# A change to a kernel

A Trainium2 kernel in Tile for eight cores. Each change is traced through the code before it is run; then its result is given, and at the end why.

## The inputs

From the reference program:

~~~python
kernel_name = 'mk_adj_resnorm_d2_adj_r2_da5f37'
~~~

The reference program's inputs, by name, type and shape, before any split over the cores:

~~~text
x: bfloat16 [6144, 128]
adj: bfloat16 [6144, 6144]
L0_gnn_u: bfloat16 [6144, 2]
L0_gnn_W1: bfloat16 [128, 128]
L0_gnn_b1: bfloat16 [128]
L0_gnn_W2: bfloat16 [128, 128]
L0_gnn_b2: bfloat16 [128]
L0_gnn_Wg: bfloat16 [256, 128]
L0_gnn_bg: bfloat16 [128]
L0_gnn_Wn: bfloat16 [128, 2]
L0_gnn_bn: bfloat16 [2]
L0_gnn_g_in: bfloat16 [128]
L0_gnn_b_in: bfloat16 [128]
L0_gnn_g_out: bfloat16 [128]
L0_gnn_b_out: bfloat16 [128]
L1_gnn_weight: bfloat16 [128, 128]
L1_gnn_bias: bfloat16 [128]
~~~

## The kernel

This version passes the check below. Lines that stand in the diff are not repeated here, as marked.

~~~python
import concourse.bass as bass
from concourse import mybir
from concourse.masks import make_identity
from concourse.kernels.custom_comms.mesh import tile_mesh_allgather_device
F32 = mybir.dt.float32
BF = mybir.dt.bfloat16
ALU = mybir.AluOpType
ACT = mybir.ActivationFunctionType
N, D, P, NCORE = 6144, 128, 128, 8
NB = N // P
# ... lines 11 to 17 stand in the diff
MAXN = 1.0 - 0.004
ZCLIP = 1.0 - 2.0 ** -23
ATMAX2 = 2.0 * 1.1334330
TINY = 1e-15
TINY2 = 1e-18
def input_shard_spec():
    rows = ("core_a", "core_b", "hbm")
    return {"adj": (rows, None), "x": (rows, None), "L0_gnn_u": (rows, None)}
def kernel(tc, ins, outs):
    nc = tc.nc
    v, s, g = nc.vector, nc.scalar, nc.gpsimd
    out = outs[0]
    x, adj = ins["x"], ins["adj"]
    def ts(o, i, s1, op0, s2=None, op1=None, eng=v):
        if op1 is None:
            eng.tensor_scalar(o, i, s1, None, op0)
        else:
# ... lines 35 to 44 stand in the diff
        def load(name, shape, ap, eng, dt=BF):
            t = cst.tile(shape, dt, name=name)
            eng.dma_start(out=t[:], in_=ap)
            return t
        col = lambda nm: ins[nm][:].rearrange("(p o) -> p o", o=1)
        row = lambda nm: ins[nm][:].partition_broadcast(P)
        SP = {mybir.EngineType.SP}
        order_sp = tc.manual_schedule(engines=SP)
        order_sp.__enter__()
        xo = load("xo", [P, NJ, D], x.rearrange("(j p) d -> p j d", p=P), nc.sync)
        wn = load("wn", [P, 2], ins["L0_gnn_Wn"][:, :], s)
        gin = load("gin", [P, 1], col("L0_gnn_g_in"), nc.sync)
        bin_ = load("bin", [P, 1], col("L0_gnn_b_in"), s)
        ub = load("ub", [P, NJ, 2], ins["L0_gnn_u"].rearrange("(j p) c -> p j c", p=P), nc.sync)
        bnb = load("bnb", [P, 2], row("L0_gnn_bn"), s)
        gB = load("gB", [P, D], row("L0_gnn_g_in"), nc.sync)
        bB = load("bB", [P, D], row("L0_gnn_b_in"), s)
        aT = [big.tile([P, NB, 2 * P], BF, name=f"aT{c}") for c in range(NJ // 2)]
        aTj = [aT[j // 2][:, :, (j % 2) * P:(j % 2 + 1) * P] for j in range(NJ)]
        anat = {}
        def load_plain(j, pieces):
            if j not in anat:
                anat[j] = nat.tile([P, N], BF, name="anat")
            for q in pieces:
# ... lines 69 to 74 stand in the diff
        wtop = cst.tile([P, 2, D], BF, name="wtop")
        wbot = cst.tile([P, 3, D], BF, name="wbot")
        brow = cst.tile([1, 3, D], BF, name="brow")
        g.dma_start(out=wtop[:, 0, :], in_=ins["L0_gnn_Wg"][0:D, :])
        g.dma_start(out=wtop[:, 1, :], in_=ins["L0_gnn_W1"][:, :])
        g.dma_start(out=wbot[:, 0, :], in_=ins["L0_gnn_Wg"][D:2 * D, :])
        g.dma_start(out=wbot[:, 2, :], in_=ins["L0_gnn_W2"][:, :])
        for i, nm in enumerate(("L0_gnn_bg", "L0_gnn_b1", "L0_gnn_b2")):
            g.dma_start(out=brow[:, i, :], in_=ins[nm][:].unsqueeze(0))
        epst = cst.tile([P, 1], F32, name="epst")
        v.memset(epst[:], LN_EPS)
        tint = cst.tile([P, 1], F32, name="tint")
        v.memset(tint[:], TINY2)
        ones = cst.tile([P, P], F32, name="ones")
        v.memset(ones[:], 1.0)
        onr = cst.tile([1, P], BF, name="onr")
        v.memset(onr[:], 1.0)
        def rstd_(o, var):
            s.activation(o, var, ACT.Ln, bias=epst[:])
            s.activation(o, o, ACT.Exp, scale=-0.5)
        def tanh_of_exp(o):
            ts(o, o, 1.0, ALU.add)
            v.reciprocal(o, o)
            ts(o, o, -2.0, ALU.mult, 1.0, ALU.add)
        wdw = cst.tile([P, 3], F32, name="wdw")
        v.tensor_tensor(wdw[:, 2:3], wn[:, 1:2], wn[:, 0:1], ALU.subtract)
        v.tensor_tensor(wdw[:, 0:1], wdw[:, 2:3], gin[:], ALU.mult)
        v.tensor_tensor(wdw[:, 1:2], wdw[:, 2:3], bin_[:], ALU.mult)
        w3t = cst.tile([P, 4], BF, name="w3t")
        rem = cst.tile([P, 2], F32, name="rem")
        v.tensor_copy(w3t[:, 0:1], wdw[:, 0:1])
        v.tensor_tensor(rem[:, 0:1], wdw[:, 0:1], w3t[:, 0:1], ALU.subtract)
        v.tensor_copy(w3t[:, 1:2], rem[:, 0:1])
        v.tensor_tensor(rem[:, 1:2], rem[:, 0:1], w3t[:, 1:2], ALU.subtract)
        v.tensor_copy(w3t[:, 2:3], rem[:, 1:2])
        uf = cst.tile([P, NJ, 2], F32, name="uf")
        ts(uf[:], ub[:], 1e-10, ALU.max, 1.0, ALU.min)
        s.activation(uf[:], uf[:], ACT.Ln)
        ts(uf[:], uf[:], 0.0, ALU.min, -1.0, ALU.mult)
        ts(uf[:], uf[:], 1e-10, ALU.add)
        s.activation(uf[:], uf[:], ACT.Ln)
        order_pe = tc.manual_schedule(engines={mybir.EngineType.PE})
        order_pe.__enter__()
        pxt = ps.tile([P, GRP, P], BF, name="pt", bufs=2)
        for j in range(NJ):
# ... lines 120 to 128 stand in the diff
                                 start=(t == 0 and j == 0), stop=(t == 2), skip_group_check=True)
        cc2 = cst.tile([P, 2], F32, name="cc2")
        bnd = cst.tile([P, 1], F32, name="bnd")
        v.tensor_tensor(bnd[:], bnb[:, 0:1], bnb[:, 1:2], ALU.subtract)
        ts(cc2[:], pc[:, 0:2], -1.0, ALU.mult)
        ngd = cst.tile([P, NJ], F32, name="ngd")
        v.tensor_tensor(ngd[:], uf[:, :, 1], uf[:, :, 0], ALU.subtract)
        ts(ngd[:], ngd[:], cc2[:, 1:2], ALU.add, bnd[:], ALU.add)
        st = cst.tile([P, NJ, 6], F32, name="st")
        mv0 = cst.tile([P, NJ, 2], F32, name="mv0")
        for j in range(NJ):
            v.bn_stats(st[:, j, :], xo[:, j, :])
        for j in range(NJ):
            v.bn_aggr(mv0[:, j, :], st[:, j, :])
        rr = cst.tile([P, NJ], F32, name="rr")
        t1 = cst.tile([P, NJ], F32, name="t1")
        gate = cst.tile([P, NJ], F32, name="gate")
        nmr = cst.tile([P, NJ], F32, name="nmr")
        rstd_(rr[:], mv0[:, :, 1])
        v.scalar_tensor_tensor(t1[:], mv0[:, :, 0], cc2[:, 0:1], pdot[:, 0:NJ], ALU.mult, ALU.add)
        v.scalar_tensor_tensor(nmr[:], mv0[:, :, 0], -1.0, rr[:], ALU.mult, ALU.mult)
        v.tensor_tensor(t1[:], t1[:], rr[:], ALU.mult)
        v.tensor_tensor(gate[:], t1[:], ngd[:], ALU.is_gt)
        xn = cst.tile([P, NJ, D], BF, name="xn")
        xg = cst.tile([P, NJ, D], BF, name="xg")
        gx = cst.tile([P, NJ, D], BF, name="gx")
        H = NJ // 2
        fl = lambda t: t[:].rearrange("p a d -> p (a d)")
        xga = [big.tile([P, NCORE, H, D], BF, name=f"xga{h}") for h in range(2)]
        bc = lambda t: t[:].unsqueeze(1).to_broadcast([P, H, D])
        block = tc.collective(replica_groups=GROUPS, shared_outs=[xga[0][:], xga[1][:]], sems=2)
        cc = block.__enter__()
        def gather(cc, sem, o, i):
            inc = cc.remote_dma_broadcast_einops(o, i, remote_sem=sem, repeat="R p f -> S p R f")
            cc.wait_inc(sem, inc, acquire=[o])
        for h in range(2):
            hs = slice(h * H, (h + 1) * H)
            for j in range(h * H, (h + 1) * H):
                if j % H == 2:
                    s.activation(xn[:, j, :], xo[:, j, :], ACT.Identity, scale=rr[:, j:j + 1], bias=nmr[:, j:j + 1])
                else:
                    ts(xn[:, j, :], xo[:, j, :], mv0[:, j, 0:1], ALU.subtract, rr[:, j:j + 1], ALU.mult)
            v.tensor_tensor(xn[:, hs, :], xn[:, hs, :], bc(gB), ALU.mult)
            v.tensor_tensor(xn[:, hs, :], xn[:, hs, :], bc(bB), ALU.add)
            for j in range(h * H, (h + 1) * H):
                if j % H == 2:
                    s.activation(xg[:, j, :], xn[:, j, :], ACT.Copy, scale=gate[:, j:j + 1])
                else:
                    ts(xg[:, j, :], xn[:, j, :], gate[:, j:j + 1], ALU.mult)
# ... lines 178 to 188 stand in the diff
        hbias = load("hbias", [P, D], row("L1_gnn_bias"), nc.sync)
# ... lines 190 to 196 stand in the diff
        ncopy = [0]
        def ptrans(j, qs=range(NB // GRP), on=None):
            for q in qs:
                pt = ps.tile([P, GRP, P], BF, name="pt", bufs=2)
                for k in range(GRP):
                    b = q * GRP + k
                    nc.tensor.transpose(pt[:, k, :], anat[j][:, b * P:(b + 1) * P], idb[:])
                o = aTj[j][:, q * GRP:(q + 1) * GRP, :]
                if on is s or (on is None and ncopy[0] % 5 in (1, 3)):
                    s.copy(o, pt[:])
                else:
                    v.tensor_copy(o, pt[:])
                ncopy[0] += 1
        v.tensor_copy(gx[:], gate[:].unsqueeze(2).to_broadcast([P, NJ, D]))
        v1T = cst.tile([P, NJ, P], BF, name="v1T")
        gT = cst.tile([P, NJ, P], BF, name="gT")
        def own_transposes():
            for src, dst in ((xn, v1T), (gx, gT)):
                pt = ps.tile([P, GRP, P], BF, name="pt", bufs=2)
# ... lines 216 to 229 stand in the diff
        v.tensor_tensor(brow[:, 1, :], brow[:, 1, :], brow[:, 2, :], ALU.subtract)
        junk = cst.tile([P, D], F32, name="junk")
        hc = cst.tile([P, 8], F32, name="hc")
        s.activation(junk[:], hbias[:], ACT.Square, accum_out=hc[:, 0:1])
        s.activation(hc[:, 1:2], hc[:, 0:1], ACT.Ln, bias=tint[:])
        s.activation(hc[:, 2:3], hc[:, 1:2], ACT.Exp, scale=0.5)
        s.activation(hc[:, 3:4], hc[:, 1:2], ACT.Exp, scale=-0.5)
        ts(hc[:, 2:3], hc[:, 2:3], 40.0, ALU.min)
        s.activation(hc[:, 2:3], hc[:, 2:3], ACT.Exp, scale=2.0)
        tanh_of_exp(hc[:, 2:3])
        v.scalar_tensor_tensor(hc[:, 4:5], hc[:, 2:3], MAXN, hc[:, 3:4], ALU.min, ALU.mult)
        hb = cst.tile([P, D], F32, name="hb")
        ts(hb[:], hbias[:], hc[:, 4:5], ALU.mult)
        v.tensor_tensor(hc[:, 5:6], hc[:, 4:5], hc[:, 4:5], ALU.mult)
        v.tensor_tensor(hc[:, 5:6], hc[:, 5:6], hc[:, 0:1], ALU.mult)
        y2 = hc[:, 5:6]
        ts(hc[:, 6:7], y2, 1.0, ALU.add)
        y21 = hc[:, 6:7]
        hbc = cst.tile([P, 1], BF, name="hbc")
        ts(hbc[:], hbcol[:], hc[:, 4:5], ALU.mult)
        wx = cst.tile([P, 130], BF, name="wx")
        neg1 = cst.tile([P, P], BF, name="neg1")
        v.memset(neg1[:], -1.0)
        wsb = cst.tile([P, D + 1], F32, name="wsb")
        x1 = [cst.tile([P, 2, D], BF, name=f"x1_{c}") for c in range(NJ // 2)]
        xta = [big.tile([P, NCORE, D], BF, name=f"xta{j}") for j in range(NJ)]
        oa = [big.tile([P, NCORE, 2, D], BF, name=f"oa{c}") for c in range(NJ // 2)]
# ... lines 257 to 409 stand in the diff
                    pS[i] = pS[pr, "bank"][:, 0, :]
# ... lines 411 to 513 stand in the diff
~~~

## The check

Each version is built for the chip and then run in the instruction-level simulator with its race detector on. The run must end, and the outputs must be finite and agree with the reference within bounds. A version can fail by a data race, a semaphore race, a deadlock, NaN or inf, wrong values, a read of memory that it has not written, or a refusal by the build. The simulator fills memory that was never written with NaN and refuses most reads of bytes that still belong to an earlier tile. Tile gives a tile its slot at its first write; tiles of one tag take their slots in the order in which the code first writes them, while other ready work may be reordered; a deadlock over slots is found when the kernel is built.

## Change 1, to the kernel above

~~~diff
--- before.py
+++ after.py
@@ -11,7 +11,7 @@
 ROWS = N // NCORE
 NJ = ROWS // P
 GROUPS = [list(range(NCORE))]
-MODES = "PPPTTT"
+MODES = "PPTTTT"
 PIECE = 16
 GRP = 8
 LN_EPS = 1e-5
@@ -35,10 +35,10 @@
             eng.tensor_scalar(o, i, s1, s2, op0, op1)
     with (
         tc.sbuf_pool(name="big", bufs=1) as big,
-        tc.sbuf_pool(name="nat", bufs=4) as nat,
+        tc.sbuf_pool(name="nat", bufs=2) as nat,
         tc.sbuf_pool(name="cst", bufs=1) as cst,
-        tc.sbuf_pool(name="wk", bufs=2) as wk,
-        tc.sbuf_pool(name="sm", bufs=3) as sm,
+        tc.sbuf_pool(name="wk", bufs=3) as wk,
+        tc.sbuf_pool(name="sm", bufs=6) as sm,
         tc.psum_pool(name="ps", bufs=1) as ps,
     ):
         s.preload_act_table_set("natural_log_exp_and_others")
@@ -69,6 +69,7 @@
                 c0, c1 = q * PIECE * P, (q + 1) * PIECE * P
                 nc.sync.dma_start(out=anat[j][:, c0:c1], in_=adj[j * P:(j + 1) * P, c0:c1])
         load_plain(0, range(3))
+        load_plain(1, range(1))
         order_sp.__exit__(None, None, None)
         idb = cst.tile([P, P], BF, name="idb")
         make_identity(nc, idb[:])
@@ -120,9 +121,9 @@
             nc.tensor.transpose(pxt[:, j, :], xo[:, j, :], idb[:])
         xT = cst.tile([P, NJ, P], BF, name="xT")
         s.copy(xT[:], pxt[:, 0:NJ, :])
-        pc = ps.tile([P, 2, 512], F32, name="E3")[:, 0, :]
+        pc = ps.tile([P, 512], F32, name="E3a")[:]
         nc.tensor.matmul(pc[:, 0:2], ones[:], wdw[:, 0:2], start=True, stop=True)
-        pdot = ps.tile([P, 512], F32, name="mx")[:]
+        pdot = ps.tile([P, 512], F32, name="E3b")[:]
         for j in range(NJ):
             for t in range(3):
                 nc.tensor.matmul(pdot[:, j:j + 1], xT[:, j, :], w3t[:, t:t + 1],
@@ -178,11 +179,10 @@
             gather(cc, cc.sems[h], xga[h][:].rearrange("p r j d -> p r (j d)"),
                    xg[:, hs, :].rearrange("p j d -> p (j d)"))
         block.__exit__(None, None, None)
-        anat[1] = nat.tile([P, N], BF, name="anat")
-        v.tensor_copy(anat[1][:, 0:1], xg[:, NJ - 1, 0:1])
+        v.tensor_copy(anat[1][:, PIECE * P:PIECE * P + 1], xg[:, NJ - 1, 0:1])
         order_sp = tc.manual_schedule(engines=SP)
         order_sp.__enter__()
-        load_plain(1, range(3))
+        load_plain(1, [1, 2])
         w3 = load("w3", [P, D], ins["L1_gnn_weight"][:, :], nc.sync)
         goutb = load("goutb", [P, D], row("L0_gnn_g_out"), nc.sync)
         boutb = load("boutb", [P, D], row("L0_gnn_b_out"), nc.sync)
@@ -190,7 +190,8 @@
         hbcol = load("hbcol", [P, 1], col("L1_gnn_bias"), nc.sync)
         for j in range(2, NJ):
             if MODES[j] == "T":
-                nc.sync.dma_start_transpose(out=aTj[j], in_=adj[j * P:(j + 1) * P, :])
+                for b0, b1 in ([(0, NB // 2), (NB // 2, NB)] if j == NJ - 1 else [(0, NB)]):
+                    nc.sync.dma_start_transpose(out=aTj[j][:, b0:b1, :], in_=adj[j * P:(j + 1) * P, b0 * P:b1 * P])
             else:
                 load_plain(j, range(3))
         order_sp.__exit__(None, None, None)
@@ -216,14 +217,6 @@
                 for j in range(NJ):
                     nc.tensor.transpose(pt[:, j, :], src[:, j, :], idb[:])
                 s.copy(dst[:], pt[:, 0:NJ, :])
-            pw = ps.tile([P, GRP, P], BF, name="pt", bufs=2)
-            nc.tensor.transpose(pw[:, 0, :], w3[:], idb[:])
-            v.tensor_copy(wx[:, 0:D], pw[:, 0, :])
-            pv = ps.tile([P, 2, 512], F32, name="E3")[:, 0, :]
-            nc.tensor.matmul(pv[:, 0:1], w3[:], hbc[:], start=True, stop=True)
-            v.tensor_copy(wx[:, D:D + 1], pv[:, 0:1])
-            nc.tensor.matmul(pv[:, 2:D + 3], neg1[:], wx[:, 0:D + 1], start=True, stop=True, skip_group_check=True)
-            v.tensor_copy(wsb[:], pv[:, 2:D + 3])
         xbo = cst.tile([P, NJ, D], F32, name="xbo")
         v.tensor_tensor(xbo[:], xo[:], boutb[:].unsqueeze(1).to_broadcast([P, NJ, D]), ALU.add)
         ts(wbot[:, 1, :], wbot[:, 2, :], -1.0, ALU.mult)
@@ -257,153 +250,317 @@
         block = tc.collective(replica_groups=GROUPS, sems=2 * NJ,
                               shared_outs=[t[:] for t in xta] + [t[:] for t in oa])
         cc = block.__enter__()
-        def meanvar(t, r, n):
-            b6 = sm.tile([P, 2, 6], F32, name="b6")
-            mv = sm.tile([P, 2, 2], F32, name="mv")
-            for k in range(n):
-                v.bn_stats(b6[:, k, :], t[:, k, :])
-                v.bn_aggr(mv[:, k, :], b6[:, k, :])
-            rstd_(r, mv[:, 0:n, 1])
-            return mv
         KO = [(h, R, j) for h in range(2) for R in range(NCORE) for j in range(H)]
+        KR = [(h, R, j) for R in range(NCORE) for h in range(2) for j in range(H)]
         pVt = {}
         def aggregate(j, bs=range(NB)):
             if j not in pVt:
                 pair = ps.tile([P, 2, P], F32, name="V")
                 pVt[j], pVt[j + 1] = pair[:, 0, :], pair[:, 1, :]
             for b in bs:
-                h, R, jj = KO[b]
+                h, R, jj = KO[b] if j < 2 else KR[b]
                 nc.tensor.matmul(pVt[j], xga[h][:, R, jj, :], aTj[j][:, R * NJ + h * H + jj, :],
                                  start=(b == 0), stop=(b == NB - 1), skip_group_check=True)
-        def chain(tiles, alone=None):
+        def op(eng, cost, dep=True, after=0.0):
+            return ("op", eng, cost, dep, after)
+        oD = lambda cost, dep=True: op("D", cost, dep)
+        oA = lambda cost, dep=True: op("A", cost, dep)
+        oE = lambda cost, dep=True, after=0.0: op("E", cost, dep, after)
+        oG = lambda cost, dep=True: op("G", cost, dep)
+        LAT = {"D": 0.13, "A": 0.14, "E": 0.12, "G": 0.13}
+        MARK = {}
+        def merge(strands, t0):
+            free = dict.fromkeys(LAT, t0)
+            live = []
+            def spawn(gen, t, rank):
+                th = {"g": gen, "ready": t, "prev": t, "rank": rank, "next": None}
+                live.append(th)
+                step(th)
+            def step(th):
+                th["next"] = next(th["g"], ("end",))
+                settle(th)
+            def settle(th):
+                while True:
+                    nx = th["next"]
+                    if nx[0] == "wait":
+                        if nx[1] not in MARK:
+                            return
+                        th["ready"] = max(th["ready"], MARK[nx[1]])
+                        th["prev"] = th["ready"]
+                    elif nx[0] == "set":
+                        MARK[nx[1]] = th["ready"] + nx[2]
+                    elif nx[0] == "spawn":
+                        spawn(nx[1], th["ready"], th["rank"] + nx[2])
+                    else:
+                        return
+                    th["next"] = next(th["g"], ("end",))
+            for rank, gen in strands:
+                spawn(gen, t0, rank)
+            while live:
+                for th in live:
+                    settle(th)
+                live[:] = [th for th in live if th["next"][0] != "end"]
+                best = None
+                for th in live:
+                    if th["next"][0] != "op":
+                        continue
+                    _, eng, cost, dep, after = th["next"]
+                    t = max(free[eng], th["ready"] if dep else th["prev"], after)
+                    if best is None or (t, th["rank"]) < best[0]:
+                        best = ((t, th["rank"]), th)
+                if best is None:
+                    assert not live, [th["next"] for th in live]
+                    break
+                (t, _), th = best
+                _, eng, cost, dep, after = th["next"]
+                free[eng] = t + cost
+                if dep:
+                    th["prev"] = t
+                th["ready"] = max(th["ready"], t + cost + LAT[eng])
+                step(th)
+        tt = v.tensor_tensor
+        stt = v.scalar_tensor_tensor
+        act = s.activation
+        mm = lambda o, l, r, **k: nc.tensor.matmul(o, l, r, skip_group_check=True, **k)
+        def stats(t, n, mv):
+            b6 = sm.tile([P, 2, 6], F32, name="b6")
+            for k in range(n):
+                yield oD(.2, k == 0)
+                v.bn_stats(b6[:, k, :], t[:, k, :])
+            for k in range(n):
+                yield oD(.075, k == 0)
+                v.bn_aggr(mv[:, k, :], b6[:, k, :])
+        def weights():
+            pw = ps.tile([P, GRP, P], BF, name="pt", bufs=2)
+            yield oE(.1)
+            nc.tensor.transpose(pw[:, 0, :], w3[:], idb[:])
+            yield oD(.14)
+            v.tensor_copy(wx[:, 0:D], pw[:, 0, :])
+            pv = ps.tile([P, 2, 256], F32, name="mx")[:, 0, :]
+            yield oE(.05)
+            mm(pv[:, 0:1], w3[:], hbc[:], start=True, stop=True)
+            yield oD(.07)
+            v.tensor_copy(wx[:, D:D + 1], pv[:, 0:1])
+            yield oE(.1)
+            mm(pv[:, 2:D + 3], neg1[:], wx[:, 0:D + 1], start=True, stop=True)
+            yield oD(.2)
+            v.tensor_copy(wsb[:], pv[:, 2:D + 3])
+            yield ("set", "wx", 0)
+        def chain(tiles, tags, go):
             n = len(tiles)
             j0 = tiles[0]
-            mm = lambda o, l, r, **k: nc.tensor.matmul(o, l, r, skip_group_check=True, **k)
-            W = lambda nm, dt=F32, **k: wk.tile([P, 2, D], dt, name=nm, **k)[:, 0:n, :]
+            ks = list(enumerate(tiles))
+            W = lambda nm, dt=F32, **kw: wk.tile([P, 2, D], dt, name=nm, **kw)[:, 0:n, :]
+            if go:
+                yield ("wait", go)
+            pE = []
+            for k, j in ks:
+                yield oE(.6)
+                pE.append(ps.tile([P, 512], F32, name=tags[k])[:])
+                mm(pE[k][:, 0:384], onr[:], fl(brow), start=True, stop=False)
+                mm(pE[k][:, 0:256], v1T[:, j, :], fl(wtop), start=False, stop=False)
+                mm(pE[k][:, 256:384], idb[:], xo[:, j, :], start=False, stop=False)
+            yield ("wait", f"V{tiles[-1]}")
             v2T = W("v2T", BF)
-            if alone == "pt":
-                pE = ps.tile([P, 512], F32, name="pt", bufs=2)[:].unsqueeze(1)
-            else:
-                pE = ps.tile([P, 2, 512], F32, name="E3")[:, 0:n, :]
-            for k, j in enumerate(tiles):
-                mm(pE[:, k, 0:384], onr[:], fl(brow), start=True, stop=False)
-                mm(pE[:, k, 0:256], v1T[:, j, :], fl(wtop), start=False, stop=False)
-                mm(pE[:, k, 256:384], idb[:], xo[:, j, :], start=False, stop=False)
-            yield
-            for k, j in enumerate(tiles):
-                v.tensor_tensor(v2T[:, k, :], pVt[j], gT[:, j, :], ALU.mult)
-                mm(pE[:, k, 0:384], v2T[:, k, :], fl(wbot), start=False, stop=True)
+            for k, j in ks:
+                yield oD(.2, k == 0)
+                tt(v2T[:, k, :], pVt[j], gT[:, j, :], ALU.mult)
+            yield ("set", f"v2T{j0}", 0)
+            for k, j in ks:
+                yield oE(.2, k == 0)
+                mm(pE[k][:, 0:384], v2T[:, k, :], fl(wbot), start=False, stop=True)
             e = W("e")
-            s.activation(e, pE[:, :, 0:128], ACT.Exp, scale=-1.0)
+            for k, j in ks:
+                yield oA(.16, k == 0)
+                act(e[:, k, :], pE[k][:, 0:128], ACT.Exp, scale=-1.0)
+            yield oD(.07 + .065 * n)
             ts(e, e, 1e18, ALU.min)
-            s.activation(e, e, ACT.Ln, bias=1.0)
-            s.activation(e, e, ACT.Exp, scale=-1.0)
+            yield oA(.1 + .1 * n)
+            act(e, e, ACT.Ln, bias=1.0)
+            yield oA(.1 + .1 * n)
+            act(e, e, ACT.Exp, scale=-1.0)
             y = W("y")
-            v.tensor_tensor(y, e, pE[:, :, 128:256], ALU.mult)
-            v.tensor_tensor(y, y, pE[:, :, 256:384], ALU.add)
+            for k, j in ks:
+                yield oD(.2, k == 0)
+                tt(y[:, k, :], e[:, k, :], pE[k][:, 128:256], ALU.mult)
+            for k, j in ks:
+                yield oD(.2, k == 0)
+                tt(y[:, k, :], y[:, k, :], pE[k][:, 256:384], ALU.add)
+            yield ("set", f"y{j0}", 0)
             q = sm.tile([P, 32, 2], F32, name="q")
             c = lambda i: q[:, i, 0:n]
-            mv = meanvar(y, c(0), n)
+            mv = sm.tile([P, 2, 2], F32, name="mv")
+            yield from stats(y, n, mv)
             yc = W("yc")
             z = W("z0", BF)
-            for k, j in enumerate(tiles):
-                v.scalar_tensor_tensor(yc[:, k, :], y[:, k, :], mv[:, k, 0:1], goutb[:], ALU.subtract, ALU.mult)
-            for k, j in enumerate(tiles):
-                v.scalar_tensor_tensor(z[:, k, :], yc[:, k, :], q[:, 0, k:k + 1], xbo[:, j, :], ALU.mult, ALU.add)
-            yield
+            yield oA(.19)
+            act(c(0), mv[:, 0:n, 1], ACT.Ln, bias=epst[:])
+            for k, j in ks:
+                yield oD(.263, False)
+                stt(yc[:, k, :], y[:, k, :], mv[:, k, 0:1], goutb[:], ALU.subtract, ALU.mult)
+            yield oA(.095, n == 1)
+            act(c(0), c(0), ACT.Exp, scale=-0.5)
+            for k, j in ks:
+                yield oD(.263, k == 0)
+                stt(z[:, k, :], yc[:, k, :], q[:, 0, k:k + 1], xbo[:, j, :], ALU.mult, ALU.add)
+            mz = sm.tile([P, 2, 2], F32, name="mz")
+            def radius():
+                yield from stats(z, n, mz)
+                yield ("set", f"mz{j0}", 0)
+                yield oA(.19)
+                act(c(1), mz[:, 0:n, 1], ACT.Ln, bias=epst[:])
+                yield oA(.19, False)
+                act(c(2), mz[:, 0:n, 1], ACT.Ln, scale=float(D), bias=tint[:])
+                yield oA(.095)
+                act(c(1), c(1), ACT.Exp, scale=-0.5)
+                yield oA(.095, False)
+                act(c(2), c(2), ACT.Exp, scale=0.5)
+                yield oD(.08)
+                tt(c(3), c(2), c(1), ALU.mult)
+                yield oD(.08, False)
+                v.reciprocal(c(19), c(2))
+                yield oD(.07)
+                ts(c(3), c(3), ZCLIP, ALU.min)
+                yield oA(.095)
+                act(c(4), c(3), ACT.Ln, bias=1.0)
+                yield oA(.095, False)
+                act(c(3), c(3), ACT.Ln, scale=-1.0, bias=1.0)
+                yield oD(.07)
+                tt(c(4), c(4), c(3), ALU.subtract)
+                yield oD(.07)
+                tt(c(4), c(4), c(19), ALU.mult)
+                yield oA(.095)
+                act(c(4), c(4), ACT.Ln)
+                yield ("set", f"u{j0}", 0)
+                x1b = W("x1b", BF)
+                for k, j in ks:
+                    yield oD(.223)
+                    ts(x1b[:, k, :], z[:, k, :], mz[:, k, 0:1], ALU.subtract, q[:, 1, k:k + 1], ALU.mult)
+                    p0 = (j % 2) * (P // 2)
+                    for h in range(2):
+                        nc.sync.dma_start(out=x1[j // 2][p0:p0 + P // 2, h, :], in_=x1b[h:P:2, k, :])
+            yield ("spawn", radius(), .1)
             pt = ps.tile([P, GRP, P], BF, name="pt", bufs=2)
-            for k in range(n):
+            for k, j in ks:
+                yield oE(.07, k == 0)
                 nc.tensor.transpose(pt[:, k, :], z[:, k, :], idb[:])
             zT = W("zT", BF)
+            yield oA(.08 + .08 * n)
             s.copy(zT, pt[:, 0:n, :])
-            mv = meanvar(z, c(1), n)
-            yield
-            if alone:
-                pM = pE[:, :, 0:256]
+            yield ("wait", "wx")
+            if n == 1:
+                pM = [pE[0][:, 0:256]]
             else:
-                pM = ps.tile([P, 2, 256], F32, name="mx")[:, 0:n, :]
+                pM = ps.tile([P, 2, 256], F32, name="mx")
+                pM = [pM[:, k, :] for k in range(n)]
             for k in range(n):
-                mm(pM[:, k, 0:D + 1], zT[:, k, :], wx[:, 0:D + 1], start=True, stop=True)
+                yield oE(.1, k == 0)
+                mm(pM[k][:, 0:D + 1], zT[:, k, :], wx[:, 0:D + 1], start=True, stop=True)
+            yield ("wait", f"mz{j0}")
             mx_ = wk.tile([P, 2, D + 1], F32, name="mx_")[:, 0:n, :]
             for k in range(n):
-                v.scalar_tensor_tensor(mx_[:, k, :], wsb[:], mv[:, k, 0:1], pM[:, k, 0:D + 1], ALU.mult, ALU.add)
+                yield oD(.264, k == 0)
+                stt(mx_[:, k, :], wsb[:], mz[:, k, 0:1], pM[k][:, 0:D + 1], ALU.mult, ALU.add)
+            yield ("set", f"mx{j0}", 0)
             mx = mx_[:, :, 0:D]
             pX = mx_[:, :, D]
-            x1b = W("x1b", BF)
-            for k, j in enumerate(tiles):
-                ts(x1b[:, k, :], z[:, k, :], mv[:, k, 0:1], ALU.subtract, q[:, 1, k:k + 1], ALU.mult)
-                p0 = (j % 2) * (P // 2)
-                for h in range(2):
-                    nc.sync.dma_start(out=x1[j // 2][p0:p0 + P // 2, h, :], in_=x1b[h:P:2, k, :])
-            tt = v.tensor_tensor
-            stt = v.scalar_tensor_tensor
-            s.activation(c(2), mv[:, 0:n, 1], ACT.Ln, scale=float(D), bias=tint[:])
-            s.activation(c(2), c(2), ACT.Exp, scale=0.5)
-            v.reciprocal(c(19), c(2))
-            tt(c(2), c(2), c(1), ALU.mult)
-            ts(c(3), c(2), ZCLIP, ALU.min)
-            s.activation(c(4), c(3), ACT.Ln, bias=1.0)
-            s.activation(c(3), c(3), ACT.Ln, scale=-1.0, bias=1.0)
-            tt(c(4), c(4), c(3), ALU.subtract)
-            tt(c(4), c(4), c(19), ALU.mult)
-            s.activation(c(4), c(4), ACT.Ln)
             jk = W("jk")
             for k in range(n):
-                s.activation(jk[:, k, :], mx[:, k, :], ACT.Square, accum_out=q[:, 5, k:k + 1])
-            s.activation(c(6), c(5), ACT.Ln, bias=tint[:])
+                yield oA(.293, k == 0)
+                act(jk[:, k, :], mx[:, k, :], ACT.Square, accum_out=q[:, 5, k:k + 1])
+            yield oA(.19)
+            act(c(6), c(5), ACT.Ln, bias=tint[:])
+            yield ("wait", f"u{j0}")
             if n == 1:
-                s.activation(c(7), c(6), ACT.Exp, scale=0.5, bias=c(4))
+                yield oA(.19)
+                act(c(7), c(6), ACT.Exp, scale=0.5, bias=c(4))
             else:
+                yield oD(.07)
                 stt(c(7), c(6), 0.5, c(4), ALU.mult, ALU.add)
-                s.activation(c(7), c(7), ACT.Exp)
-            s.activation(c(7), c(7), ACT.Exp, scale=-1.0)
-            s.activation(c(6), c(6), ACT.Exp, scale=-0.5)
+                yield oA(.095)
+                act(c(7), c(7), ACT.Exp)
+            yield oA(.095)
+            act(c(7), c(7), ACT.Exp, scale=-1.0)
+            yield oA(.095, False)
+            act(c(6), c(6), ACT.Exp, scale=-0.5)
+            yield oD(.07)
+            ts(c(7), c(7), 0.5, ALU.mult, 0.5, ALU.add)
+            yield oD(.07, False)
             stt(c(8), c(6), 2.0, pX, ALU.mult, ALU.mult)
-            ts(c(7), c(7), 0.5, ALU.mult, 0.5, ALU.add)
+            yield oD(.08)
             v.reciprocal(c(7), c(7))
+            yield oD(.07)
             ts(c(7), c(7), -1.0, ALU.add, MAXN, ALU.min)
+            yield oD(.07)
             tt(c(9), c(7), c(8), ALU.mult)
+            yield oD(.07, False)
             tt(c(10), c(7), c(7), ALU.mult)
+            yield oD(.13)
             ts(c(13), c(10), y2, ALU.mult, 1.0, ALU.add)
+            yield oD(.13, False)
+            stt(c(12), c(10), y2, c(9), ALU.add, ALU.add)
+            yield oD(.07)
             tt(c(13), c(13), c(9), ALU.add)
-            stt(c(12), c(10), y2, c(9), ALU.add, ALU.add)
+            yield oD(.07, False)
+            ts(c(12), c(12), 0.0, ALU.max)
+            yield oD(.07)
             ts(c(13), c(13), TINY, ALU.max)
+            yield oD(.08)
             v.reciprocal(c(13), c(13))
-            ts(c(11), c(9), 1.0, ALU.add)
-            ts(c(12), c(12), 0.0, ALU.max)
+            yield oD(.07)
             tt(c(12), c(12), c(13), ALU.mult)
-            s.activation(c(14), c(12), ACT.Ln, bias=tint[:])
-            ts(c(15), c(10), -1.0, ALU.mult, 1.0, ALU.add)
-            v.reciprocal(c(16), c(15))
-            stt(c(17), c(11), y2, c(7), ALU.add, ALU.mult)
-            tt(c(17), c(17), c(6), ALU.mult)
-            tt(c(17), c(17), c(16), ALU.mult)
             num = W("num")
-            for k in range(n):
-                stt(num[:, k, :], mx[:, k, :], q[:, 17, k:k + 1], hb[:], ALU.mult, ALU.add)
-            stt(c(15), c(15), 0.5, c(13), ALU.mult, ALU.mult)
-            s.activation(c(16), c(14), ACT.Exp, scale=0.5)
+            def numer():
+                yield oD(.07)
+                ts(c(15), c(10), -1.0, ALU.mult, 1.0, ALU.add)
+                yield oD(.07, False)
+                ts(c(11), c(9), 1.0, ALU.add)
+                yield oD(.08)
+                v.reciprocal(c(20), c(15))
+                yield oD(.13, False)
+                stt(c(17), c(11), y2, c(7), ALU.add, ALU.mult)
+                yield oD(.07)
+                tt(c(17), c(17), c(6), ALU.mult)
+                yield oD(.07, False)
+                stt(c(21), c(15), 0.5, c(13), ALU.mult, ALU.mult)
+                yield oD(.07)
+                tt(c(17), c(17), c(20), ALU.mult)
+                for k in range(n):
+                    yield oD(.263, k == 0)
+                    stt(num[:, k, :], mx[:, k, :], q[:, 17, k:k + 1], hb[:], ALU.mult, ALU.add)
+                yield ("set", f"num{j0}", 0)
+            yield ("spawn", numer(), .1)
+            yield oA(.19)
+            act(c(14), c(12), ACT.Ln, bias=tint[:])
+            yield oA(.095)
+            act(c(16), c(14), ACT.Exp, scale=0.5)
+            yield oA(.095, False)
+            act(c(14), c(14), ACT.Exp, scale=-0.5)
+            yield oD(.07)
             ts(c(16), c(16), MAXN, ALU.min)
-            s.activation(c(18), c(16), ACT.Ln, bias=1.0)
-            s.activation(c(16), c(16), ACT.Ln, scale=-1.0, bias=1.0)
-            s.activation(c(14), c(14), ACT.Exp, scale=-0.5)
-            tt(c(15), c(15), c(14), ALU.mult)
+            yield oA(.095)
+            act(c(18), c(16), ACT.Ln, bias=1.0)
+            yield oA(.095, False)
+            act(c(16), c(16), ACT.Ln, scale=-1.0, bias=1.0)
+            yield ("wait", f"num{j0}")
+            yield oD(.07, False)
+            tt(c(21), c(21), c(14), ALU.mult)
+            yield oD(.07)
             tt(c(18), c(18), c(16), ALU.subtract)
-            tt(c(18), c(18), c(15), ALU.mult)
-            xt = W("xt", BF, bufs=3)
-            for k, j in enumerate(tiles):
+            yield oD(.07)
+            tt(c(18), c(18), c(21), ALU.mult)
+            xt = W("xt", BF)
+            for k, j in ks:
+                yield oD(.196, k == 0)
                 ts(xt[:, k, :], num[:, k, :], q[:, 18, k:k + 1], ALU.mult)
                 gather(cc, cc.sems[j], xta[j][:], xt[:, k, :])
-            yield
+                yield ("set", f"xt{j}", 2.9)
         outv = out.rearrange("(r c p h) d -> c p r (h d)", c=NJ // 2, p=P, h=2)
         pS = {}
-        def l1(i, slots):
+        def l1(i, j):
             pr, h = divmod(i, 2)
-            first = False
             if i not in pS:
-                first = True
                 if pr < 2 and h:
-                    first = False
                     pS[i] = pS[pr, "bank"][:, 1, :]
                 elif pr < 2:
                     pS[pr, "bank"] = ps.tile([P, 2, P], F32, name="S", bufs=2)
@@ -411,103 +568,90 @@
                 elif h == 0:
                     pS[i] = ps.tile([P, P], F32, name="V")[:]
                 else:
-                    pS[i] = ps.tile([P, 512], F32, name="pt", bufs=2)[:, 0:P]
-            for j in slots:
-                for R in range(NCORE):
-                    nc.tensor.matmul(pS[i], aT[pr][:, R * NJ + j, h:2 * P:2], xta[j][:, R, :],
-                                     start=first, stop=(j == NJ - 1 and R == NCORE - 1), skip_group_check=True)
-                    first = False
-        def epi1(tiles):
+                    pS[i] = ps.tile([P, 512], F32, name="mx")[:, 0:P]
+            for R in range(NCORE):
+                mm(pS[i], aT[pr][:, R * NJ + j, h:2 * P:2], xta[j][:, R, :],
+                   start=(j == 0 and R == 0 and not (pr < 2 and h)), stop=(j == NJ - 1 and R == NCORE - 1))
+        def finish(tiles):
             n = len(tiles)
+            ks = list(enumerate(tiles))
+            yield ("wait", f"S{tiles[-1]}")
             q = sm.tile([P, 10, 2], F32, name="q1")
             c = lambda k: q[:, k, 0:n]
-            R_ = wk.tile([P, 2, P], F32, name="R_")
-            j1 = wk.tile([P, 2, P], F32, name="j1")
-            for k, i in enumerate(tiles):
-                v.tensor_scalar(R_[:, k, :], pS[i], 0.0, None, ALU.max)
-                s.activation(j1[:, k, :], pS[i], ACT.Square, accum_out=q[:, 0, k:k + 1])
-                s.activation(j1[:, k, :], R_[:, k, :], ACT.Square, accum_out=q[:, 1, k:k + 1])
-            s.activation(q[:, 2:4, 0:n], q[:, 0:2, 0:n], ACT.Ln, bias=tint[:])
-            v.tensor_tensor(c(4), c(3), c(2), ALU.subtract)
-            v.scalar_tensor_tensor(c(4), c(4), ATMAX2, c(3), ALU.add, ALU.min)
-            s.activation(c(5), c(4), ACT.Exp, scale=0.5)
-            s.activation(c(5), c(5), ACT.Exp, scale=-2.0)
-            s.activation(c(6), c(3), ACT.Exp, scale=-0.5)
+            R_ = wk.tile([P, 2, P], F32, name="R_", bufs=4)
+            j1 = wk.tile([P, 2, P], F32, name="j1", bufs=4)
+            for k, i in ks:
+                yield oD(.2, k == 0)
+                ts(R_[:, k, :], pS[i], 0.0, ALU.max)
+                yield oA(.25, False)
+                act(j1[:, k, :], pS[i], ACT.Square, accum_out=q[:, 0, k:k + 1])
+            for k, i in ks:
+                yield oA(.293, False)
+                act(j1[:, k, :], R_[:, k, :], ACT.Square, accum_out=q[:, 1, k:k + 1])
+            yield oA(.19)
+            act(q[:, 2:4, 0:n], q[:, 0:2, 0:n], ACT.Ln, bias=tint[:])
+            yield oD(.07)
+            tt(c(4), c(3), c(2), ALU.subtract)
+            yield oA(.095, False)
+            act(c(6), c(3), ACT.Exp, scale=-0.5)
+            yield oD(.07)
+            stt(c(4), c(4), ATMAX2, c(3), ALU.add, ALU.min)
+            yield oA(.095)
+            act(c(5), c(4), ACT.Exp, scale=0.5)
+            yield oA(.095)
+            act(c(5), c(5), ACT.Exp, scale=-2.0)
+            yield oD(.07)
             ts(c(5), c(5), 0.5, ALU.mult, 0.5, ALU.add)
+            yield oD(.08)
             v.reciprocal(c(5), c(5))
+            yield oD(.07)
             ts(c(5), c(5), -1.0, ALU.add, MAXN, ALU.min)
-            v.tensor_tensor(c(5), c(5), c(6), ALU.mult)
-            z = wk.tile([P, 2, D], F32, name="z")
-            for k, i in enumerate(tiles):
-                v.scalar_tensor_tensor(z[:, k, :], R_[:, k, :], q[:, 5, k:k + 1], x1[i // 2][:, i % 2, :], ALU.mult, ALU.add)
-            mv = meanvar(z, c(7), n)
+            yield oD(.07)
+            tt(c(5), c(5), c(6), ALU.mult)
+            z = wk.tile([P, 2, D], F32, name="z", bufs=4)
+            for k, i in ks:
+                yield oD(.263, k == 0)
+                stt(z[:, k, :], R_[:, k, :], q[:, 5, k:k + 1], x1[i // 2][:, i % 2, :], ALU.mult, ALU.add)
+            mv = sm.tile([P, 2, 2], F32, name="mv1")
+            yield from stats(z, n, mv)
+            yield oA(.19)
+            act(c(7), mv[:, 0:n, 1], ACT.Ln, bias=epst[:])
+            yield oA(.095)
+            act(c(7), c(7), ACT.Exp, scale=-0.5)
             o = wk.tile([P, 2, D], BF, name="o", bufs=3)
-            for k, i in enumerate(tiles):
+            for k, i in ks:
                 pr, h = divmod(i, 2)
-                if k == 0:
-                    v.scalar_tensor_tensor(c(8), mv[:, 0:n, 0], -1.0, c(7), ALU.mult, ALU.mult)
-                ts(o[:, k, :], z[:, k, :], q[:, 7, k:k + 1], ALU.mult, q[:, 8, k:k + 1], ALU.add, eng=g)
+                yield oD(.256, k == 0)
+                ts(o[:, k, :], z[:, k, :], mv[:, k, 0:1], ALU.subtract, q[:, 7, k:k + 1], ALU.mult)
                 gather(cc, cc.sems[NJ + i], oa[pr][:, :, h, :], o[:, k, :])
                 if h == 1:
                     nc.sync.dma_start(out=outv[pr], in_=oa[pr][:].rearrange("p r h d -> p r (h d)"))
-        V = aggregate
-        run = lambda ch: next(ch, None)
-        if True:
-            c01, c23, c4, c5 = chain([0, 1]), chain([2, 3]), chain([4], "E3"), chain([5], "pt")
-            ptrans(0)
-            V(0, range(0, 24))
-            ptrans(1, range(0, 2))
-            V(0, range(24, NB))
-            ptrans(1, range(2, 4))
-            own_transposes()
-            ptrans(1, range(4, 6))
-            V(1)
-            run(c01)
-            ptrans(2, range(0, 2))
-            run(c01)
-            ptrans(2, range(2, 6))
-            V(2)
-            run(c01)
-            V(3, range(0, 8))
-            run(c01)
-            V(3, range(8, NB))
-            run(c23)
-            V(4, range(0, 8))
-            run(c23)
-            V(4, range(8, NB))
-            V(5, range(0, 8))
-            run(c4)
-            V(5, range(8, 16))
-            run(c4)
-            V(5, range(16, 32))
-            run(c23)
-            V(5, range(32, 40))
-            run(c23)
-            V(5, range(40, NB))
-            run(c5)
-            l1(0, [0])
-            run(c5)
-            l1(0, [1])
-            run(c4)
-            l1(1, [0])
-            run(c4)
-            l1(1, [1])
-            for i in (2, 3):
-                l1(i, [0, 1])
-            run(c5)
-            l1(4, [0])
-            run(c5)
-            l1(4, [1])
-            l1(5, [0, 1])
-            for sl in (2, 3, 4):
-                for i in range(NJ):
-                    l1(i, [sl])
-            for i in (0, 2):
-                l1(i, [5])
-                l1(i + 1, [5])
-                epi1([i, i + 1])
-            for i in (4, 5):
-                l1(i, [5])
-                epi1([i])
+        def spine():
+            for j, t in ((1, 31.0), (2, 35.5), (3, 41.0), (4, 46.7), (5, 49.7)):
+                for b in range(0, NB, GRP):
+                    yield oE(.53, False, t if j < 5 or b < NB // 2 else 52.6)
+                    aggregate(j, range(b, b + GRP))
+                yield ("set", f"V{j}", .1)
+            order = [(i, j) for j in range(4) for i in range(4)] + [(i, j) for i in (4, 5) for j in range(4)]
+            order += [(i, j) for j in (4, 5) for i in range(NJ)]
+            for i, j in order:
+                yield ("wait", f"xt{j}")
+                if i == 4:
+                    yield ("wait", "v2T5")
+                yield oE(.53, False, 57.0)
+                l1(i, j)
+                if j == NJ - 1:
+                    yield ("set", f"S{i}", .1)
+        ptrans(0)
+        own_transposes()
+        ptrans(1, range(0, 2))
+        aggregate(0)
+        ptrans(1, range(2, 6))
+        order = tc.manual_schedule(engines={mybir.EngineType.DVE, mybir.EngineType.Activation})
+        order.__enter__()
+        merge([(0, chain([0, 1], ("E3a", "E3b"), None)), (0, weights()), (1, chain([2, 3], ("E3a", "E3b"), "y0")),
+               (2, chain([4], ("E3a",), "y2")), (3, chain([5], ("E3b",), "y2")),
+               (4, finish([0, 1])), (5, finish([2, 3])), (6, finish([4])), (7, finish([5])), (9, spine())], 31.0)
+        order.__exit__(None, None, None)
         order_pe.__exit__(None, None, None)
         block.__exit__(None, None, None)
~~~

### Trace

1. Hunks in order.
 - MODES: slot 2 goes from P to T.
 - Pools: `nat` 4→2, `wk` 2→3, `sm` 3→6.
 - `load_plain(1, range(1))` is issued early.
 - PSUM tags: `E3` (two banks) becomes `E3a` and `E3b`; `pdot` moves from `mx` to `E3b`.
 - The pacing copy moves to column 2048 of `anat[1]`, and pieces 1 and 2 load after it.
 - The j=5 DMA transpose is split in two.
 - The weights block leaves `own_transposes` and uses `mx`.
 - `aggregate` takes order KR for j≥2.
 - `chain`, `finish`, `spine` and `weights` become generators emitted by `merge`, with PE, DVE and ACT in manual order.
 - l1(5) moves from `pt` to `mx`; `o` moves from GpSimd to DVE.

2. PSUM banks: pt 2, V 1, S 2, E3a 1, E3b 1, mx 1, so 8 of 8. The largest tiles, `[P,512]` and `[P,2,256]` F32, are 2048 B each. It fits.

3. SBUF: `nat` drops two tiles of 12288 B, so −24576. The `wk` chain tags take about 8.7 KB per buffer, and `R_`, `j1` and `z` go from 2 to 4 buffers; together that adds about 14.5 KB, and `sm` adds under 2 KB. The total falls.

4. `anat`: only j=0 and j=1 are plain, so two tiles meet two buffers. Piece 0 is columns 0–2047. `v.tensor_copy(anat[1][:, PIECE * P:PIECE * P + 1], ...)` writes column 2048, which piece 1 then overwrites; that is a tracked write after write. `ptrans(1, range(0, 2))` reads blocks 0–15, all of piece 0, and `range(2, 6)` reads the rest. All 48 blocks are written before they are read.

5. Transposes: j=5 writes blocks 0–23 from columns 0–3071, then 24–47 from 3072–6143, which tile `aTj[5]` exactly. All are on `nc.sync`, one stream, so the two-stream corruption that the Trainium skill describes does not arise. KR at b=0..23 is R=0..3, whose index `R * NJ + h * H + jj` spans 0–23, the first half. KR is a permutation of 48, and lhs and rhs use the same (h,R,jj).

6. Do any marks go unset, tripping `assert not live`? V1–V5 come from the spine, `wx` from weights, y0 and y2 from chains 01 and 23. mz, u and num come under each j0, xt0–xt5 from the chains, S0–S5 from the spine, and v2T5 from chain [5]. Chains wait V1, V3, V4, V5; finish waits S1, S3, S4, S5. Every wait has a setter that does not wait on its waiter: the spine finishes the aggregates without waiting on any chain mark, and its l1 steps then wait on chains that need only V marks from the spine.

7. Emission: an instruction runs in `step` when its op is picked, so a `set` follows the instruction. Emission order therefore respects data flow except where separate strands share data.
 - radius/main: mz and u are waited for.
 - numer/main: numer is spawned after c(13) is inverted; main waits num before `tt(c(21), c(21), c(14), ...)`.
 - c(20) and c(21) replace reused rows, and q has 32 rows. In place c(14) and c(3) are overwritten only after their earlier reader on ACT.

8. Slot question: tag V has one buffer. PE at t=31 holds two pE steps (1.2), weights (0.25) and six aggregate(1) steps (3.18), ending near 35.6. The next spine step may start at max(35.6, 35.5), while v2T of chain 01 waits for V1, near 35.85. So the first group of aggregate(2), which claims the V slot, may be emitted before the DVE reads of pair (0,1). Does that cycle? PE waits for those two DVE reads. They need aggregate(1) and gT, both earlier. DVE ops ahead of them are the weights copies, fed by PE ops emitted around 31–34, before aggregate(2). No PE work behind aggregate(2) is needed, so PE stalls briefly and goes on.

9. Pair (4,5): spine time 46.7 against V3 near 44.5, so v2T of 2 and 3 is emitted first. l1(4) claims V only after `yield ("wait", "v2T5")`; the spine has passed V4 long before, and v2T4 precedes xt4, but is v2T4 surely ahead of l1(4)? V4 is set near 50 and l1 starts at 57 or later, so yes; even reversed, v2T4 needs no later PE work.

10. Other slots. E3a/E3b: chain 23 waits y0, chains 4 and 5 wait y2, each set after the last PSUM read of y. mx: pv, then chain 01 after `wx`, then chain 23 about ten microseconds later, then l1(5) after xt3 was waited for, which lies past chain 23's `mx_`. pt: each reuse lies two tiles after a copied one. wk has 3 buffers for four chains, with chain 5's writes far past chain 01's reads. `b6` has twelve short-lived uses over 6. `o` has 3 for four: the last waits for the sends of an earlier `o` tile.

11. Written bits: S pair. l1(0, j=0) carries `start`; l1(1) has no start and finds its columns cleared by that first_mm on the same bank, and order (0,0),(1,0) keeps that. V pair: start of j+1 comes after j's sum is complete, clearing bits, not data. v2T4 may read bank V while aggregate(5) writes its other half; Tile orders same-bank accesses of one tensor. With n=1, `pM = [pE[0][:, 0:256]]` is written after zT, which depends on y's reads of that bank.

12. Strands finish([4]) and finish([5]): the latter emits the output DMA of `oa[2]`, both halves. Could it precede the gather of half 0? Both strands run identical op lists; S4 is marked before S5 and rank 6 beats 7. At any equal op index strand 4 has no later ready time, so it is picked first. The gather of half 0 comes first. Likewise x1[2] is written by chains 4 and 5 right after u, well before S4.

13. Operand legality: each `tt` on PSUM has one PSUM input, the `o` scalars are `[P,1]` F32, GpSimd touches no PSUM. `finish` gives `(z-mean)*rstd`, equal to the former scale-and-bias form. The c(3), c(12), c(17) and c(18) algebra matches the old text.

14. Weighing: riskiest is the V slot claimed by aggregate(2) possibly ahead of v2T; it is closed because `tt(v2T[:, k, :], pVt[j], gT[:, j, :], ALU.mult)` needs only earlier PE work. The second risk, the DMA of `oa[2]`, is closed by rank. No certain fault remains; a pass is forecast, the residue being slot handling under three manual orders.

Verdict before the run: it passes the check (chance of passing: 81 in 100).

### Result

The version passed the check.

## Why change 1 passed

A near version deadlocked:

~~~text
concourse.bass_interp.DeadlockException: Deadlock detected!
Tile R__535 (needed by I-1528, InstTensorScalarPtr from kernel.py::33) is waiting for a slot of tag 'R_' (without tag= or offset=, a tile's tag is its name) of pool 'wk' (bufs=3); all of that tag's slots are held by R__526, R__529, R__532.
If the tiles on a line above must be live at the same time, raise bufs= for their tag or give some of them another tag.
Core 0, ins I-1532, InstTensorScalarPtr from kernel.py::35 deadlocked waiting for instruction I-1528, InstTensorScalarPtr from kernel.py::33 to start in instruction I-1532
[cut]
~~~

From that version to this one:

~~~diff
--- before.py
+++ after.py
@@ -576,9 +576,9 @@
             n = len(tiles)
             ks = list(enumerate(tiles))
+            yield ("wait", f"S{tiles[-1]}")
             q = sm.tile([P, 10, 2], F32, name="q1")
             c = lambda k: q[:, k, 0:n]
-            R_ = wk.tile([P, 2, P], F32, name="R_")
-            j1 = wk.tile([P, 2, P], F32, name="j1")
-            yield ("wait", f"S{tiles[-1]}")
+            R_ = wk.tile([P, 2, P], F32, name="R_", bufs=4)
+            j1 = wk.tile([P, 2, P], F32, name="j1", bufs=4)
             for k, i in ks:
                 yield oD(.2, k == 0)
@@ -609,5 +609,5 @@
             yield oD(.07)
             tt(c(5), c(5), c(6), ALU.mult)
-            z = wk.tile([P, 2, D], F32, name="z")
+            z = wk.tile([P, 2, D], F32, name="z", bufs=4)
             for k, i in ks:
                 yield oD(.263, k == 0)
~~~

The tightest place is the tail, where four `finish` strands share the tags `R_`, `j1` and `z`. Under `order = tc.manual_schedule(engines={mybir.EngineType.DVE, mybir.EngineType.Activation})` the DVE runs in the order in which `merge` emits. If a fourth tile's first write is emitted before the DVE op that frees one of the first three, it waits for a slot that only a later op on the same engine can free.

The near version shows this. `wk` has bufs=3, and `R__535` waits while `R__526, R__529, R__532` hold every slot. I-1532, a later TensorScalarPtr, waits for I-1528 to start. An `R_` tile stays live until `stt(z[:, k, :], R_[:, k, :], ...)`, far down the strand, so four interleaved strands need four.

Here `R_ = wk.tile([P, 2, P], F32, name="R_", bufs=4)` and the same `bufs=4` on `j1` and `z` give each of the four `finish` calls its own slot. No reuse remains in those tags, whatever order `merge` picks. The differing lines also move the S wait above the `tile()` calls; since a slot is taken at first write, the message ties to the count rather than to that move. `o` keeps `bufs=3`, and the run shows that its fourth tile finds a slot.

On a chip. No chip run of this version is shown, and a pass in the simulator leaves that open.

The trace in hindsight. The forecast was right, but the deciding place was never examined. Step 3 met "`R_`, `j1` and `z` go from 2 to 4 buffers" only as space; step 10, the slot check, passes over these tags, and the closing step picks the V slot as riskiest. Step 8's V-slot argument is sound and the pass agrees with it.

Step 10 is right in "`b6` has twelve short-lived uses over 6". `stats` allocates one `b6` per call: two calls in each of four chains and one in each of four `finish` strands, so 4·2+4 = 12 uses; that count holds. Step 10's "about ten microseconds later" is an estimate from the cost model. The result settles the doubt over slot handling under manual orders, for this emission order.

To carry over. When several generator strands are merged into one manual engine order, count for each tag how many tiles can be live between first write and last access across strands, and compare that with `bufs`.
